# Attention averaging matmuls given their own step list and issued at the head of each pipeline slot in the decoder's software schedule

A Trainium2 kernel in Tile, reviewed for correctness before it was run.

## The reference

~~~python
import numpy as np
import jax
import jax.numpy as jnp
def _softmax(x, axis=-1):
    return jax.nn.softmax(x, axis=axis)
def _gelu(x):
    return jax.nn.gelu(x, approximate=True)
def _silu(x):
    return jax.nn.silu(x)
def _sigmoid(x):
    return jax.nn.sigmoid(x)
def _layernorm(x, axis=-1, eps=1e-05):
    m = jnp.mean(x, axis=axis, keepdims=True)
    v = jnp.var(x, axis=axis, keepdims=True)
    return (x - m) / jnp.sqrt(v + eps)
def _scatter_add(tgt, idx, src, axis=0):
    return tgt.at[idx].add(src)
def _segment_sum(src, seg, n):
    return jax.ops.segment_sum(src, seg, n)
kernel_name = 'mk_decoder_preln_d1_seqx_r4_672255'
def setup_inputs(seed: int=0):
    np.random.seed(seed)
    _w = jnp.asarray
    def _rec_inputs():
        import jax
        import jax.numpy as jnp
        _rk = jax.random.key(seed)
        x = -0.0002928 + 1 * jax.random.normal(jax.random.fold_in(_rk, 1), (32, 112, 256), jnp.float32)
        _lenS = 112 - jax.random.randint(jax.random.fold_in(_rk, 7), (32,), 0, max(1, 112 // 4) + 1, jnp.int32)
        _lenS2 = 375 - jax.random.randint(jax.random.fold_in(_rk, 8), (32,), 0, max(1, 375 // 4) + 1, jnp.int32)
        _ctx_1024P = jax.random.normal(jax.random.fold_in(_rk, 11), (32, 16, 256), jnp.float32)
        _ctx_1024c = jax.random.dirichlet(jax.random.fold_in(_rk, 511), 0.3 * jnp.ones((16,), jnp.float32), (32, 375))
        _ctx_1024t = jnp.einsum('bsk,bkd->bsd', _ctx_1024c, _ctx_1024P)
        _ctx_1024t = _ctx_1024t * jax.lax.rsqrt(jnp.mean(jnp.square(_ctx_1024t)) + 1e-12) * 0.953939
        ctx_1024 = -1.39393e-06 + 0.999914 * (_ctx_1024t + 0.3 * jax.random.normal(jax.random.fold_in(_rk, 611), (32, 375, 256), jnp.float32))
        return (x, ctx_1024)
    x, ctx_1024 = _rec_inputs()
    def _L0_attn_setup():
        import jax, jax.numpy as jnp
        import numpy as np
        import math
        D_MODEL = 256
        N_HEADS = 16
        D_HEAD = D_MODEL // N_HEADS
        WINDOW = 64
        SCALE = 1.0 / math.sqrt(D_HEAD)
        def _window_mask(seq_len: int) -> jnp.ndarray:
            i = jnp.arange(seq_len)[:, None]
            j = jnp.arange(seq_len)[None, :]
            allowed = (j <= i) & (j > i - WINDOW)
            return jnp.where(allowed, 0.0, -jnp.inf).astype(jnp.float32)
        key = jax.random.key(seed)
        kx, kqkv, kout = jax.random.split(key, 3)
        x = jax.random.normal(kx, (2, 512, D_MODEL), dtype=jnp.float32)
        lim_qkv = math.sqrt(6.0 / (D_MODEL + 3 * D_MODEL))
        W_qkv = jax.random.uniform(kqkv, (D_MODEL, 3 * D_MODEL), dtype=jnp.float32, minval=-lim_qkv, maxval=lim_qkv)
        lim_out = math.sqrt(6.0 / (D_MODEL + D_MODEL))
        W_out = jax.random.uniform(kout, (D_MODEL, D_MODEL), dtype=jnp.float32, minval=-lim_out, maxval=lim_out)
        return {'x': x, 'W_qkv': W_qkv, 'W_out': W_out}
    _L0_attn_all = _L0_attn_setup()
    _L0_attn_in = {k: v for k, v in _L0_attn_all.items() if k in ('W_qkv', 'W_out')}
    del _L0_attn_all
    def _L0_xattn_setup():
        import jax, jax.numpy as jnp
        import numpy as np
        E = 256
        H = 16
        D = E // H
        NUM_BUCKETS = 32
        MAX_DISTANCE = 128
        def _relative_position_bucket(rel, num_buckets=NUM_BUCKETS, max_distance=MAX_DISTANCE):
            nb = num_buckets // 2
            buckets = (rel > 0).astype(jnp.int32) * nb
            rel = jnp.abs(rel)
            max_exact = nb // 2
            is_small = rel < max_exact
            rel_f = jnp.maximum(rel, 1).astype(jnp.float32)
            large = max_exact + (jnp.log(rel_f / max_exact) / np.log(max_distance / max_exact) * (nb - max_exact)).astype(jnp.int32)
            large = jnp.minimum(large, nb - 1)
            return buckets + jnp.where(is_small, rel, large)
        key = jax.random.key(seed)
        ks = jax.random.split(key, 6)
        B, S, K = (2, 512, 512)
        w = 0.02
        return {'hidden_states': jax.random.normal(ks[0], (B, S, E), jnp.float32), 'key_value_states': jax.random.normal(ks[1], (B, K, E), jnp.float32), 'Wq': jax.random.normal(ks[2], (E, E), jnp.float32) * w, 'Wkv': jax.random.normal(ks[3], (E, 2 * E), jnp.float32) * w, 'Wo': jax.random.normal(ks[4], (E, E), jnp.float32) * w, 'rel_bias': jax.random.normal(ks[5], (NUM_BUCKETS, H), jnp.float32) * w}
    _L0_xattn_all = _L0_xattn_setup()
    _L0_xattn_in = {k: v for k, v in _L0_xattn_all.items() if k in ('Wq', 'Wkv', 'Wo', 'rel_bias')}
    del _L0_xattn_all
    def _L0_ffn_setup():
        import jax, jax.numpy as jnp
        import numpy as np
        D_MODEL, D_FF, N_EXPERTS, TOP_K = (256, 512, 8, 2)
        B, S = (2, 512)
        key = jax.random.key(seed)
        ks = jax.random.split(key, 6)
        sd = 1.0 / np.sqrt(D_MODEL)
        sf = 1.0 / np.sqrt(D_FF)
        return {'x': jax.random.normal(ks[0], (B, S, D_MODEL), jnp.float32), 'router_w': jax.random.normal(ks[1], (N_EXPERTS, D_MODEL), jnp.float32) * sd, 'gate_w': jax.random.normal(ks[2], (N_EXPERTS, D_MODEL, D_FF), jnp.float32) * sd, 'gate_b': jnp.zeros((N_EXPERTS, D_FF), jnp.float32), 'up_w': jax.random.normal(ks[3], (N_EXPERTS, D_MODEL, D_FF), jnp.float32) * sd, 'up_b': jnp.zeros((N_EXPERTS, D_FF), jnp.float32), 'down_w': jax.random.normal(ks[4], (N_EXPERTS, D_FF, D_MODEL), jnp.float32) * sf, 'down_b': jnp.zeros((N_EXPERTS, D_MODEL), jnp.float32)}
    _L0_ffn_all = _L0_ffn_setup()
    _L0_ffn_in = {k: v for k, v in _L0_ffn_all.items() if k in ('router_w', 'gate_w', 'gate_b', 'up_w', 'up_b', 'down_w', 'down_b')}
    del _L0_ffn_all
    return {'x': x, 'ctx_1024': ctx_1024, 'L0_attn_W_qkv': _L0_attn_in['W_qkv'], 'L0_attn_W_out': _L0_attn_in['W_out'], 'L0_xattn_Wq': _L0_xattn_in['Wq'], 'L0_xattn_Wkv': _L0_xattn_in['Wkv'], 'L0_xattn_Wo': _L0_xattn_in['Wo'], 'L0_xattn_rel_bias': _L0_xattn_in['rel_bias'], 'L0_ffn_router_w': _L0_ffn_in['router_w'], 'L0_ffn_gate_w': _L0_ffn_in['gate_w'], 'L0_ffn_gate_b': _L0_ffn_in['gate_b'], 'L0_ffn_up_w': _L0_ffn_in['up_w'], 'L0_ffn_up_b': _L0_ffn_in['up_b'], 'L0_ffn_down_w': _L0_ffn_in['down_w'], 'L0_ffn_down_b': _L0_ffn_in['down_b']}
def reference(x, ctx_1024, L0_attn_W_qkv, L0_attn_W_out, L0_xattn_Wq, L0_xattn_Wkv, L0_xattn_Wo, L0_xattn_rel_bias, L0_ffn_router_w, L0_ffn_gate_w, L0_ffn_gate_b, L0_ffn_up_w, L0_ffn_up_b, L0_ffn_down_w, L0_ffn_down_b):
    import jax
    import jax.numpy as jnp
    def _L0_attn_ref(x, W_qkv, W_out):
        import jax, jax.numpy as jnp
        import numpy as np
        import math
        D_MODEL = 256
        N_HEADS = 16
        D_HEAD = D_MODEL // N_HEADS
        WINDOW = 64
        SCALE = 1.0 / math.sqrt(D_HEAD)
        def _window_mask(seq_len: int) -> jnp.ndarray:
            i = jnp.arange(seq_len)[:, None]
            j = jnp.arange(seq_len)[None, :]
            allowed = (j <= i) & (j > i - WINDOW)
            return jnp.where(allowed, 0.0, -jnp.inf).astype(jnp.float32)
        B, S, _ = x.shape
        qkv = x @ W_qkv
        qkv = qkv.reshape(B, S, 3, N_HEADS, D_HEAD)
        qkv = jnp.transpose(qkv, (2, 0, 3, 1, 4))
        q, k, v = (qkv[0], qkv[1], qkv[2])
        scores = jnp.einsum('bhsd,bhtd->bhst', q, k) * SCALE
        scores = scores + _window_mask(S)[None, None]
        weights = jax.nn.softmax(scores, axis=-1)
        out = jnp.einsum('bhst,bhtd->bhsd', weights, v)
        out = jnp.transpose(out, (0, 2, 1, 3)).reshape(B, S, D_MODEL)
        return out @ W_out
    def _L0_xattn_ref(hidden_states, key_value_states, Wq, Wkv, Wo, rel_bias):
        import jax, jax.numpy as jnp
        import numpy as np
        E = 256
        H = 16
        D = E // H
        NUM_BUCKETS = 32
        MAX_DISTANCE = 128
        def _relative_position_bucket(rel, num_buckets=NUM_BUCKETS, max_distance=MAX_DISTANCE):
            nb = num_buckets // 2
            buckets = (rel > 0).astype(jnp.int32) * nb
            rel = jnp.abs(rel)
            max_exact = nb // 2
            is_small = rel < max_exact
            rel_f = jnp.maximum(rel, 1).astype(jnp.float32)
            large = max_exact + (jnp.log(rel_f / max_exact) / np.log(max_distance / max_exact) * (nb - max_exact)).astype(jnp.int32)
            large = jnp.minimum(large, nb - 1)
            return buckets + jnp.where(is_small, rel, large)
        B, S, _ = hidden_states.shape
        K = key_value_states.shape[1]
        q = (hidden_states @ Wq).reshape(B, S, H, D).transpose(0, 2, 1, 3)
        kv = (key_value_states @ Wkv).reshape(B, K, 2, H, D)
        k = kv[:, :, 0].transpose(0, 2, 1, 3)
        v = kv[:, :, 1].transpose(0, 2, 1, 3)
        scores = jnp.einsum('bhsd,bhkd->bhsk', q, k)
        rel = jnp.arange(K)[None, :] - jnp.arange(S)[:, None]
        buckets = _relative_position_bucket(rel)
        bias = rel_bias[buckets].transpose(2, 0, 1)[None]
        scores = scores + bias
        attn = jax.nn.softmax(scores.astype(jnp.float32), axis=-1).astype(scores.dtype)
        out = jnp.einsum('bhsk,bhkd->bshd', attn, v).reshape(B, S, E)
        return out @ Wo
    def _L0_ffn_ref(x, router_w, gate_w, gate_b, up_w, up_b, down_w, down_b):
        import jax, jax.numpy as jnp
        import numpy as np
        D_MODEL, D_FF, N_EXPERTS, TOP_K = (256, 512, 8, 2)
        B, S = (2, 512)
        b, s, d = x.shape
        xf = x.reshape(b * s, d)
        n = xf.shape[0]
        router_logits = xf @ router_w.T
        probs = jax.nn.softmax(router_logits, axis=-1)
        topv, topi = jax.lax.top_k(probs, TOP_K)
        mask = jnp.zeros_like(probs).at[jnp.arange(n)[:, None], topi].set(1.0)
        probs = probs * mask
        probs = probs / (probs.sum(axis=-1, keepdims=True) + 1e-09)
        g = jnp.einsum('nd,edf->nef', xf, gate_w) + gate_b
        u = jnp.einsum('nd,edf->nef', xf, up_w) + up_b
        h = jax.nn.silu(g) * u
        expert_out = jnp.einsum('nef,efd->ned', h, down_w) + down_b
        y = jnp.einsum('ne,ned->nd', probs, expert_out)
        return y.reshape(b, s, d)
    x = x + _L0_attn_ref(_layernorm(x, axis=-1), L0_attn_W_qkv, L0_attn_W_out)
    x = x + _L0_xattn_ref(_layernorm(x, axis=-1), ctx_1024, L0_xattn_Wq, L0_xattn_Wkv, L0_xattn_Wo, L0_xattn_rel_bias)
    x = x + _L0_ffn_ref(_layernorm(x, axis=-1), L0_ffn_router_w, L0_ffn_gate_w, L0_ffn_gate_b, L0_ffn_up_w, L0_ffn_up_b, L0_ffn_down_w, L0_ffn_down_b)
    return x
_drawn_inputs = setup_inputs
def setup_inputs(seed=0):
    import zlib
    import numpy as np
    out = dict(_drawn_inputs(seed))
    spreads = {'L0_ffn_gate_b': (0.0, 0.1), 'L0_ffn_up_b': (0.0, 0.1), 'L0_ffn_down_b': (0.0, 0.1)}
    factors = {'L0_xattn_rel_bias': 51.035}
    for name, (base, spread) in spreads.items():
        noise = np.random.default_rng([zlib.crc32(name.encode()), seed]).standard_normal(out[name].shape)
        drawn = base * np.exp(spread * noise) if base else spread * noise
        out[name] = jnp.asarray(drawn.astype(out[name].dtype))
    for name, factor in factors.items():
        out[name] = (out[name] * factor).astype(out[name].dtype)
    return out
~~~

## The kernel before

This version passed the check below.

~~~python
from contextlib import ExitStack
from functools import partial
import numpy as np
import concourse.bass as bass
import concourse.tile as tile
from concourse import mybir
from concourse.masks import make_identity
from concourse._compat import with_exitstack
F32 = mybir.dt.float32
I32 = mybir.dt.int32
AF = mybir.ActivationFunctionType
ALU = mybir.AluOpType
AX = mybir.AxisListType
PSUM = bass.MemoryType.PSUM
DRAM = bass.MemoryType.DRAM
B, S, D = 32, 112, 256
H, DH = 16, 16
K = 375
WINDOW = 64
NBUCKET = 32
E, FF = 8, 512
P = 128
GB = 4
NG = B // GB
GT = GB * S
KC = 125
NKC = K // KC
NC2 = D // P
NFC = FF // P
NREL = S + K - 1
MASKED = -1.0e30
FAR = 3.0e38
EPS = 1e-5
CAP = B * S
ST = 256
NH = ST // P
NT = 2 * B * S // ST + E - 1
NONE = E * CAP
IN_ORDER = {mybir.EngineType.PE, mybir.EngineType.DVE, mybir.EngineType.Activation}
FILLS = 28
WROW = NC2 * FF * 2 + NFC * D + 2 * NFC
def _bucket(rel):
    n = abs(rel)
    starts = (12, 16, 23, 32, 46, 64, 91)
    b = n if n < 8 else 8 + sum(n >= s for s in starts)
    return b + (16 if rel > 0 else 0)
def _one_hot_buckets():
    t = np.zeros((NBUCKET, NREL), np.float32)
    for j in range(NREL):
        t[_bucket(K - 1 - j), j] = 1.0
    return t
def _head_parity():
    odd = (np.arange(P) // DH) % 2
    return np.stack([1 - odd, odd], 1).astype(np.float32)
@with_exitstack
def decoder_kernel(
    ctx: ExitStack,
    tc: tile.TileContext,
    x: bass.AP,
    ctx_t: bass.AP,
    w_qkv: bass.AP,
    w_out: bass.AP,
    wq: bass.AP,
    wkv: bass.AP,
    wo: bass.AP,
    rel_bias: bass.AP,
    router_t: bass.AP,
    expert_w: bass.AP,
    down_b: bass.AP,
    one_hot: bass.AP,
    parity: bass.AP,
    out: bass.AP,
):
    nc = tc.nc
    const = ctx.enter_context(tc.tile_pool(name="const", bufs=1))
    resid = ctx.enter_context(tc.tile_pool(name="resid", bufs=1))
    slots = ctx.enter_context(tc.tile_pool(name="slots", bufs=1, space=DRAM))
    xs = [resid.tile([S, GB, D], F32, tag=f"x{g}", name=f"x{g}") for g in range(NG)]
    first = resid.tile([S, B, E], F32, name="first")
    chosen = resid.tile([S, B, E], F32, name="chosen")
    at = resid.tile([S, 2, B], F32, name="at")
    share = resid.tile([S, 2, B], F32, name="share")
    taken = resid.tile([P, E], F32, name="taken")
    xslots = slots.tile([E * CAP + 1, D], F32, name="xslots")
    yslots = slots.tile([NT * ST, D], F32, name="yslots")
    def load_x(g):
        nc.sync.dma_start(xs[g], x[g * GB:(g + 1) * GB].rearrange("b s d -> s b d"))
    load_x(0)
    ident = const.tile([P, P], F32, name="ident")
    make_identity(nc, ident)
    par = const.tile([P, 2], F32, name="par")
    nc.sync.dma_start(par, parity)
    with ExitStack() as att:
        wpool = att.enter_context(tc.tile_pool(name="wpool", bufs=1))
        one = att.enter_context(tc.tile_pool(name="one", bufs=1))
        two = att.enter_context(tc.tile_pool(name="two", bufs=2))
        small = att.enter_context(tc.tile_pool(name="small", bufs=3))
        dram = att.enter_context(tc.tile_pool(name="dram", bufs=1, space=DRAM))
        ps_sc = att.enter_context(tc.tile_pool(name="ps_sc", bufs=4, space=PSUM))
        ps_tr = att.enter_context(tc.tile_pool(name="ps_tr", bufs=2, space=PSUM))
        ps_pj = att.enter_context(tc.tile_pool(name="ps_pj", bufs=2, space=PSUM))
        def weight(name, ap, n):
            t = wpool.tile([P, NC2, n], F32, tag=name, name=name)
            nc.sync.dma_start(t, ap.rearrange("(c p) n -> p c n", p=P))
            return t
        w_qkv_sb = weight("w_qkv_sb", w_qkv, 3 * D)
        w_out_sb = weight("w_out_sb", w_out, D)
        hot = two.tile([NBUCKET, NREL], F32, tag="ct", name="hot")
        nc.sync.dma_start(hot, one_hot)
        rb = wpool.tile([NBUCKET, H], F32, name="rb")
        nc.sync.dma_start(rb, rel_bias)
        wq_sb = weight("wq_sb", wq, D)
        wkv_sb = weight("wkv_sb", wkv, 2 * D)
        wo_sb = weight("wo_sb", wo, D)
        rw_sb = weight("rw_sb", router_t, E)
        db_sb = wpool.tile([E, D], F32, name="db_sb")
        nc.sync.dma_start(db_sb, down_b)
        for g in range(1, NG):
            load_x(g)
        neghalf = wpool.tile([S, GB], F32, name="neghalf")
        nc.gpsimd.memset(neghalf, -0.5)
        wmask = wpool.tile([S, S], F32, name="wmask")
        nc.gpsimd.memset(wmask, 0.0)
        nc.gpsimd.affine_select(
            out=wmask, in_=wmask, compare_op=ALU.is_ge, fill=MASKED,
            base=0, pattern=[[-1, S]], channel_multiplier=1,
        )
        nc.gpsimd.affine_select(
            out=wmask, in_=wmask, compare_op=ALU.is_gt, fill=MASKED,
            base=WINDOW, pattern=[[1, S]], channel_multiplier=-1,
        )
        before = wpool.tile([S, E, E], F32, name="before")
        nc.gpsimd.memset(before, 1.0)
        nc.gpsimd.affine_select(
            out=before, in_=before, compare_op=ALU.is_gt, fill=0.0,
            base=0, pattern=[[1, E], [-1, E]], channel_multiplier=0,
        )
        earlier = wpool.tile([S, S], F32, name="earlier")
        nc.gpsimd.memset(earlier, 1.0)
        nc.gpsimd.affine_select(
            out=earlier, in_=earlier, compare_op=ALU.is_gt, fill=0.0,
            base=0, pattern=[[1, S]], channel_multiplier=-1,
        )
        ones = wpool.tile([S, P], F32, name="ones")
        nc.gpsimd.memset(ones, 1.0)
        for e in range(E):
            nc.gpsimd.memset(taken[:, e:e + 1], float(e * CAP))
        zeros = wpool.tile([P, D], F32, name="zeros")
        nc.gpsimd.memset(zeros, 0.0)
        nc.sync.dma_start(xslots[NONE:NONE + 1, :], zeros[0:1, :D])
        vps = ps_pj.tile([P, 512], F32, tag="pj", name="vps")
        nc.tensor.matmul(vps[:H, :NREL], rb, hot, start=True, stop=True)
        by_rel = two.tile([H, NREL], F32, tag="ct", name="by_rel")
        nc.vector.tensor_copy(by_rel, vps[:H, :NREL])
        by_rel_d = dram.tile([H, NREL], F32, name="by_rel_d")
        nc.sync.dma_start(by_rel_d, by_rel)
        bias = wpool.tile([S, H, K], F32, name="bias")
        nc.sync.dma_start(
            bias,
            bass.AP(
                tensor=by_rel_d.tensor, offset=by_rel_d.offset,
                ap=[[1, S], [NREL, H], [1, K]],
            ),
        )
        all_sent, scored = [], {}
        def follow(ins, others, reason):
            for other in others:
                tc.add_manual_dep(
                    ins, other.name,
                    mybir.DependencyInfo(mybir.DependencyClass.Sync, mybir.DependencyReason.DATA),
                    reason=reason,
                )
        def padded(name, rows, n):
            t = wpool.tile([rows, n, H, 2 * DH], F32, name=name)
            nc.gpsimd.memset(t, 0.0)
            nc.gpsimd.memset(t[:, :, :, DH:DH + 1], 1.0)
            return t
        v_self = padded("v_self", S, GB)
        v_cross = [padded(f"v_cross{i}", KC, NKC) for i in range(2)]
        normed, self_in, cross_q, keys, turned, avs = {}, {}, {}, {}, {}, {}
        def norm(g, n):
            xg = xs[g]
            st = small.tile([S, GB, nc.vector.BN_STATS_DIM], F32, tag="st", name=f"st{g}_{n}")
            mv = small.tile([S, GB, nc.vector.BN_AGGR_DIM], F32, tag="mv", name=f"mv{g}_{n}")
            rstd = small.tile([S, GB], F32, tag="rstd", name=f"rstd{g}_{n}")
            shift = small.tile([S, GB], F32, tag="shift", name=f"shift{g}_{n}")
            xn = two.tile([S, GB, D], F32, tag="xn", name=f"xn{g}_{n}")
            for b in range(GB):
                nc.vector.bn_stats(out=st[:, b, :], in_=xg[:, b, :])
                nc.vector.bn_aggr(out=mv[:, b, :], in_=st[:, b, :])
            nc.gpsimd.tensor_scalar(rstd, mv[:, :, 1], EPS, None, op0=ALU.add)
            nc.gpsimd.tensor_tensor(rstd, rstd, neghalf, op=ALU.pow)
            nc.gpsimd.tensor_tensor(shift, mv[:, :, 0], rstd, op=ALU.mult)
            nc.gpsimd.tensor_scalar(shift, shift, -1.0, None, op0=ALU.mult)
            normed[g, n] = xn, rstd, shift
        def scale(g, n, b2):
            xn, rstd, shift = normed[g, n][:3]
            for b in (2 * b2, 2 * b2 + 1):
                nc.scalar.activation(
                    xn[:, b, :], xs[g][:, b, :], AF.Identity,
                    bias=shift[:, b:b + 1], scale=rstd[:, b:b + 1],
                )
            if b2 == 1:
                normed[g, n] = [xn]
        def norm_t(g, n, c):
            if c == 0:
                normed[g, n].append(one.tile([P, NC2, GT], F32, tag="xnT", name=f"xnT{g}_{n}"))
            xn, xnT = normed[g, n]
            tp = ps_pj.tile([P, GB, S], F32, tag="pj", name=f"tp{g}_{n}_{c}")
            for b in range(GB):
                nc.tensor.transpose(tp[:, b, :], xn[:, b, c * P:(c + 1) * P], ident[:S, :S])
            nc.scalar.copy(xnT[:, c, :], tp.rearrange("p b s -> p (b s)"))
        def project(ps, w, xT):
            for k in range(NC2):
                nc.tensor.matmul(ps, w[:, k, :], xT[:, k, :], start=(k == 0), stop=(k == NC2 - 1))
        def by_parity(dst, ps):
            for p in range(2):
                nc.scalar.mul(dst[:, p, :], ps, par[:, p:p + 1])
        def self_q(g, c):
            if c == 0:
                self_in[g] = (
                    one.tile([P, NC2, GT], F32, tag="q_self", name=f"q_self{g}"),
                    one.tile([P, NC2, 2, GT], F32, tag="k_self", name=f"k_self{g}"),
                )
            ps = ps_pj.tile([P, GT], F32, tag="pj", name=f"qps{g}_{c}")
            project(ps, w_qkv_sb[:, :, c * P:(c + 1) * P], normed[g, 1][1])
            nc.scalar.mul(self_in[g][0][:, c, :], ps, DH ** -0.5)
        def self_k(g, c):
            ps = ps_pj.tile([P, GT], F32, tag="pj", name=f"kps{g}_{c}")
            project(ps, w_qkv_sb[:, :, D + c * P:D + (c + 1) * P], normed[g, 1][1])
            by_parity(self_in[g][1][:, c], ps)
        def heads(v):
            return v.rearrange("q (h d) -> q h d", d=DH)
        def self_v(g, b2):
            xnT = normed[g, 1][1]
            ps = ps_pj.tile([S, 2, D], F32, tag="pj", name=f"vps{g}_{b2}")
            for i in range(2):
                b = 2 * b2 + i
                for k in range(NC2):
                    nc.tensor.matmul(
                        ps[:, i, :], xnT[:, k, b * S:(b + 1) * S], w_qkv_sb[:, k, 2 * D:3 * D],
                        start=(k == 0), stop=(k == NC2 - 1),
                    )
            nc.scalar.copy(
                v_self[:, 2 * b2:2 * b2 + 2, :, 0:DH],
                ps.rearrange("q i (h d) -> q i h d", d=DH),
            )
        def cross_queries(g, c):
            if c == 0:
                cross_q[g] = two.tile([P, NC2, 2, GT], F32, tag="q_cross", name=f"q_cross{g}")
            ps = ps_pj.tile([P, GT], F32, tag="pj", name=f"q2ps{g}_{c}")
            project(ps, wq_sb[:, :, c * P:(c + 1) * P], normed[g, 2][1])
            by_parity(cross_q[g][:, c], ps)
        def load_context(g, b):
            ct = two.tile([P, NC2, K], F32, tag="ct", name=f"ct{g}_{b}")
            nc.sync.dma_start(ct, ctx_t[g * GB + b].rearrange("(c p) k -> p c k", p=P))
            keys[g, b] = [ct]
        def cross_k(g, b, c):
            if c == 0:
                keys[g, b].append(two.tile([P, NC2, K], F32, tag="kT", name=f"kT{g}_{b}"))
            ct, kT = keys[g, b]
            ps = ps_pj.tile([P, K], F32, tag="pj", name=f"k2ps{g}_{b}_{c}")
            project(ps, wkv_sb[:, :, c * P:(c + 1) * P], ct)
            nc.scalar.copy(kT[:, c, :], ps)
        def cross_v(g, b, js):
            ct = keys[g, b][0]
            ps = ps_pj.tile([KC, len(js), D], F32, tag="pj", name=f"v2ps{g}_{b}_{js[0]}")
            for i, j in enumerate(js):
                for k in range(NC2):
                    nc.tensor.matmul(
                        ps[:, i, :], ct[:, k, j * KC:(j + 1) * KC], wkv_sb[:, k, D:2 * D],
                        start=(k == 0), stop=(k == NC2 - 1),
                    )
            nc.scalar.copy(
                v_cross[b % 2][:, js[0]:js[-1] + 1, :, 0:DH],
                ps.rearrange("q i (h d) -> q i h d", d=DH),
            )
        def weights_of(kind, g, b, s):
            return two.tile([S, 4, K], F32, tag="w", name=f"{kind}w{g}_{b}_{s}", bufs=3)
        def turned_of(kind, g, b, s):
            return two.tile([KC, NKC, 4, S], F32, tag="wT", name=f"{kind}wT{g}_{b}_{s}", bufs=3)
        def self_score(g, b, c):
            qT, kM = self_in[g]
            at_b = slice(b * S, (b + 1) * S)
            sc = [
                ps_sc.tile([S, 2, S], F32, tag="sc", name=f"ssc{g}_{b}_{c}_{r}") for r in range(4)
            ]
            for r in range(4):
                rows = slice(32 * r, 32 * r + 32)
                nc.tensor.matmul(
                    sc[r], qT[rows, c, at_b], kM[rows, c, :, at_b], start=True, stop=True
                )
            w = weights_of("s", g, b, c)
            w = w[:, :, 0:2 * S].rearrange("q r (p k) -> q r p k", p=2)
            top = small.tile([S, 4, 2], F32, tag="top_self", name=f"stop{g}_{b}_{c}")
            for r in range(4):
                nc.vector.tensor_tensor(
                    w[:, r], sc[r], wmask.unsqueeze(1).to_broadcast([S, 2, S]), op=ALU.add
                )
            nc.vector.tensor_reduce(top, w, AX.X, ALU.max)
            nc.gpsimd.tensor_tensor(
                w, w, top.unsqueeze(3).to_broadcast([S, 4, 2, S]), op=ALU.subtract
            )
            return w
        def self_weigh(g, b, c, p, w):
            if p == 0:
                turned["s", g, b, c] = turned_of("s", g, b, c)
            tp = ps_tr.tile([S, 4, S], F32, tag="tr", name=f"str{g}_{b}_{c}_{p}")
            for r in range(4):
                nc.tensor.transpose(tp[:, r, :], w[:, r, p, :], ident[:S, :S])
            nc.scalar.activation(turned["s", g, b, c][:S, p], tp, AF.Exp)
        def self_average(g, b, c):
            wT = turned.pop(("s", g, b, c))
            if c == 0:
                avs[g, 1, b] = one.tile([P, 4, S], F32, tag="out_t1", name=f"out_t1_{g}_{b}")
            av = ps_pj.tile([P, 2, S], F32, tag="pj", name=f"sav{g}_{b}_{c}")
            for p in range(2):
                for r in range(4):
                    nc.tensor.matmul(
                        av[32 * r:32 * r + 32, p, :], v_self[:, b, 8 * c + 2 * r + p, :],
                        wT[:S, p, r, :], start=True, stop=True,
                    )
            nc.scalar.copy(avs[g, 1, b][:, 2 * c:2 * c + 2, :], av)
        def cross_score(g, b, s):
            c, p = divmod(s, 2)
            kT = keys[g, b][1]
            w = weights_of("c", g, b, s)
            low = small.tile([S, 4], F32, tag="low", name=f"clow{g}_{b}_{s}")
            sc = [ps_sc.tile([S, K], F32, tag="sc", name=f"csc{g}_{b}_{s}_{r}") for r in range(4)]
            for r in range(4):
                rows = slice(32 * r, 32 * r + 32)
                scored[g, b, s] = nc.tensor.matmul(
                    sc[r], cross_q[g][rows, c, p, b * S:(b + 1) * S], kT[rows, c, :],
                    start=True, stop=True,
                ).ins
            for r in range(4):
                nc.vector.tensor_tensor_reduce(
                    out=w[:, r, :], in0=sc[r], in1=bias[:, 8 * c + 2 * r + p, :],
                    scale=-1.0, scalar=FAR, op0=ALU.add, op1=ALU.min,
                    accum_out=low[:, r:r + 1],
                )
            nc.gpsimd.tensor_tensor(
                w, w, low.unsqueeze(2).to_broadcast([S, 4, K]), op=ALU.subtract
            )
            return w
        def cross_weigh(g, b, s, j, w):
            if j == 0:
                turned["c", g, b, s] = turned_of("c", g, b, s)
            tp = ps_tr.tile([KC, 4, S], F32, tag="tr", name=f"ctr{g}_{b}_{s}_{j}")
            for r in range(4):
                nc.tensor.transpose(tp[:, r, :], w[:, r, j * KC:(j + 1) * KC], ident[:S, :S])
            nc.scalar.activation(turned["c", g, b, s][:, j], tp, AF.Exp, scale=-1.0)
        def cross_average(g, b, half):
            v = v_cross[b % 2]
            if half == 0:
                avs[g, 2, b] = one.tile([P, 4, S], F32, tag="out_t2", name=f"out_t2_{g}_{b}")
            av = ps_pj.tile([P, 2, S], F32, tag="pj", name=f"cav{g}_{b}_{half}")
            for p in range(2):
                wT = turned.pop(("c", g, b, 2 * half + p))
                for j in range(NKC):
                    for r in range(4):
                        nc.tensor.matmul(
                            av[32 * r:32 * r + 32, p, :], v[:, j, 8 * half + 2 * r + p, :],
                            wT[:, j, r, :], start=(j == 0), stop=(j == NKC - 1),
                        )
            nc.scalar.copy(avs[g, 2, b][:, 2 * half:2 * half + 2, :], av)
        def divide(g, n, b):
            out_t = avs[g, n, b]
            tq = ps_pj.tile([S, 4, 4, 2 * DH], F32, tag="pj", name=f"tq{g}_{n}_{b}")
            for s in range(4):
                nc.tensor.transpose(
                    tq[:, s].rearrange("q r d -> q (r d)"), out_t[:, s, :], ident
                )
            tq = tq.rearrange("q s r d -> q (s r) d")
            tot = small.tile([S, H], F32, tag="tot_av", name=f"tot{g}_{n}_{b}")
            o = one.tile([S, H, DH], F32, tag=f"o{n}", name=f"o{g}_{n}_{b}")
            nc.vector.reciprocal(tot, tq[:, :, DH])
            nc.vector.tensor_tensor(
                o, tq[:, :, 0:DH], tot.unsqueeze(2).to_broadcast([S, H, DH]), op=ALU.mult
            )
            avs[g, n, b] = o
        def turn(g, n, b):
            o = avs[g, n, b].rearrange("q h d -> q (h d)")
            ot = ps_pj.tile([P, NC2, S], F32, tag="pj", name=f"ot{g}_{n}_{b}")
            for c in range(NC2):
                nc.tensor.transpose(ot[:, c, :], o[:, c * P:(c + 1) * P], ident[:S, :S])
            oT = one.tile([P, NC2, S], F32, tag=f"oT{n}", name=f"oT{g}_{n}_{b}")
            nc.scalar.copy(oT, ot)
            avs[g, n, b] = oT
        def attended(g, n, b):
            oT, w = avs.pop((g, n, b)), (w_out_sb, wo_sb)[n - 1]
            ps = ps_pj.tile([S, D], F32, tag="pj", name=f"ops{g}_{n}_{b}")
            for c in range(NC2):
                nc.tensor.matmul(
                    ps, oT[:, c, :], w[:, c, :], start=(c == 0), stop=(c == NC2 - 1)
                )
            nc.vector.tensor_tensor(xs[g][:, b, :], xs[g][:, b, :], ps, op=ALU.add)
        def of_two(v, out, g):
            mine = slice(g * GB, (g + 1) * GB)
            part = small.tile([S, 2, GB, E], F32, tag="part", name=f"part{g}")
            nc.gpsimd.tensor_tensor(part[:, 0], v, first[:, mine, :], op=ALU.mult)
            nc.gpsimd.tensor_tensor(part[:, 1], v, chosen[:, mine, :], op=ALU.mult)
            nc.gpsimd.tensor_tensor(part[:, 1], part[:, 1], part[:, 0], op=ALU.subtract)
            nc.vector.tensor_reduce(out[:, :, mine], part, AX.X, ALU.add)
        gates_of = {}
        probs = {}
        four = [S, GB, E, E]
        def choose(g):
            xnT = normed[g, 3][1]
            lg = ps_pj.tile([S, GB, E], F32, tag="pj", name=f"lg{g}")
            for b in range(GB):
                for k in range(2):
                    nc.tensor.matmul(
                        lg[:, b, :], xnT[:, k, b * S:(b + 1) * S], rw_sb[:, k, :],
                        start=(k == 0), stop=(k == NC2 - 1),
                    )
            top = small.tile([S, GB], F32, tag="top", name=f"top{g}")
            pr = small.tile([S, GB, E], F32, tag="pr", name=f"pr{g}")
            nc.vector.tensor_reduce(top, lg, AX.X, ALU.max)
            nc.vector.tensor_tensor(
                pr, lg, top.unsqueeze(2).to_broadcast([S, GB, E]), op=ALU.subtract
            )
            nc.scalar.activation(pr, pr, AF.Exp)
            probs[g] = [pr]
        def rank(g):
            pr = probs[g][0]
            tot = small.tile([S, GB], F32, tag="tot", name=f"tot{g}")
            nc.vector.tensor_reduce(tot, pr, AX.X, ALU.add)
            nc.vector.reciprocal(tot, tot)
            nc.gpsimd.tensor_tensor(
                pr, pr, tot.unsqueeze(2).to_broadcast([S, GB, E]), op=ALU.mult
            )
            mine = pr.unsqueeze(3).to_broadcast(four)
            other = pr.unsqueeze(2).to_broadcast(four)
            gt = small.tile(four, F32, tag="gt", name=f"gt{g}", bufs=1)
            eq = small.tile(four, F32, tag="eq", name=f"eq{g}", bufs=1)
            nc.vector.tensor_tensor(gt, other, mine, op=ALU.is_gt)
            nc.vector.tensor_tensor(eq, other, mine, op=ALU.is_equal)
            probs[g] += [gt, eq]
        def front(g):
            pr, gt, eq = probs[g]
            nc.gpsimd.tensor_tensor(
                eq, eq, before.unsqueeze(1).to_broadcast(four), op=ALU.mult
            )
            nc.gpsimd.tensor_tensor(gt, gt, eq, op=ALU.add)
        def gate(g):
            pr, gt, _ = probs.pop(g)
            rank = small.tile([S, GB, E], F32, tag="rank", name=f"rank{g}")
            nc.vector.tensor_reduce(rank, gt, AX.X, ALU.add)
            mine = slice(g * GB, (g + 1) * GB)
            nc.vector.tensor_scalar(first[:, mine, :], rank, 0.5, None, op0=ALU.is_lt)
            nc.vector.tensor_scalar(chosen[:, mine, :], rank, 1.5, None, op0=ALU.is_lt)
            nc.gpsimd.tensor_tensor(pr, pr, chosen[:, mine, :], op=ALU.mult)
            gates_of[g] = pr
        def weight_gates(g):
            pr = gates_of[g]
            tot2 = small.tile([S, GB], F32, tag="tot", name=f"tot2{g}")
            nc.vector.tensor_reduce(tot2, pr, AX.X, ALU.add)
            nc.vector.tensor_scalar(tot2, tot2, 1e-9, None, op0=ALU.add)
            nc.vector.reciprocal(tot2, tot2)
            gates = small.tile([S, GB, E], F32, tag="gates", name=f"gates{g}")
            nc.gpsimd.tensor_tensor(
                gates, pr, tot2.unsqueeze(2).to_broadcast([S, GB, E]), op=ALU.mult
            )
            gates_of[g] = gates
        rows_of = {}
        def count(g):
            mine = slice(g * GB, (g + 1) * GB)
            count = ps_pj.tile([P, 2, GB * E], F32, tag="pj", name=f"count{g}")
            picks = chosen[:, mine, :].rearrange("s b e -> s (b e)")
            nc.tensor.matmul(count[:S, 0, :], earlier, picks, start=True, stop=True)
            nc.tensor.matmul(count[:, 1, :], ones, picks, start=True, stop=True)
            row = small.tile([S, GB, E], F32, tag="row", name=f"row{g}")
            for b in range(GB):
                cols = slice(b * E, (b + 1) * E)
                nc.vector.tensor_tensor(
                    row[:, b, :], count[:S, 0, cols], taken[:S], op=ALU.add
                )
                nc.vector.tensor_tensor(taken, taken, count[:, 1, cols], op=ALU.add)
            rows_of[g] = row
        def address(g):
            row, mine = rows_of[g], slice(g * GB, (g + 1) * GB)
            of_two(row, at, g)
            to = small.tile([S, 2, GB], I32, tag="to", name=f"to{g}")
            nc.vector.tensor_copy(to, at[:, :, mine])
            rows_of[g] = to
            of_two(gates_of[g], share, g)
        def send(g, b):
            to, xn = rows_of[g], normed[g, 3][0]
            for k in range(2):
                sent = nc.gpsimd.indirect_dma_start(
                    out=xslots, out_offset=bass.IndirectOffsetOnAxis(
                        ap=to[:, k, b:b + 1], axis=0),
                    in_=xn[:, b, :], in_offset=None,
                )
                tc.declare_no_dep(sent.ins, group="sent", reason="rows differ")
                tc.add_to_no_dep_group("sent", sent.ins)
                all_sent.append(sent.ins)
        def blank(i, after):
            n = NONE // FILLS
            part = xslots[i * n:(i + 1) * n, :].rearrange("(p n) d -> p n d", p=P)
            filled = nc.sync.dma_start(part, zeros.unsqueeze(1).to_broadcast([P, n // P, D]))
            follow(filled.ins, [scored[after]], "not sooner")
        turned_gates = {}
        def turn_gates(g):
            gates = gates_of.pop(g)
            tp = ps_pj.tile([E, GB, S], F32, tag="pj", name=f"gtp{g}")
            for b in range(GB):
                nc.tensor.transpose(tp[:, b, :], gates[:, b, :], ident[:S, :S])
            gT = small.tile([E, GB, S], F32, tag="gT", name=f"gT{g}", bufs=1)
            nc.scalar.copy(gT, tp)
            turned_gates[g] = gT
        def down_bias(g):
            gT = turned_gates.pop(g)
            for b2 in range(GB // 2):
                ps = ps_pj.tile([S, 2, D], F32, tag="pj", name=f"dbps{g}_{b2}")
                for i in range(2):
                    nc.tensor.matmul(
                        ps[:, i, :], gT[:, 2 * b2 + i, :], db_sb, start=True, stop=True
                    )
                half = xs[g][:, 2 * b2:2 * b2 + 2, :]
                nc.vector.tensor_tensor(half, half, ps, op=ALU.add)
        steps, items = {}, {}
        def put(slot, fn, *args):
            steps.setdefault(slot, []).append(partial(fn, *args))
        def finish(slot, g, n, b):
            for i, fn in ((0, divide), (2, turn), (3, attended)):
                put(slot + i, fn, g, n, b)
        def put_norm(norm_at, norm_t_at, g, n):
            put(norm_at, norm, g, n)
            for c in range(NC2):
                put(norm_at + 1 + c, scale, g, n, c)
                put(norm_t_at, norm_t, g, n, c)
        def put_self_inputs(g, norm_at, norm_t_at, q_at, k_at, v_at):
            put_norm(norm_at, norm_t_at, g, 1)
            for c in range(NC2):
                put(q_at, self_q, g, c)
                put(k_at, self_k, g, c)
                put(v_at + c, self_v, g, c)
        def put_queries(g, norm_at, norm_t_at, q_at):
            put_norm(norm_at, norm_t_at, g, 2)
            for c in range(NC2):
                put(q_at + c, cross_queries, g, c)
        def put_route(g, norm_at):
            put_norm(norm_at, norm_at + 3, g, 3)
            for i, fn in enumerate((choose, rank, front, gate, weight_gates, count, address)):
                put(norm_at + 4 + i, fn, g)
            for b in range(GB):
                put(norm_at + 11 + b, send, g, b)
            put(norm_at + 10, turn_gates, g)
            put(norm_at + 12, down_bias, g)
        lead = 20
        slot_of = {}
        def place(slot, it):
            items[slot] = it
            slot_of[it] = slot
        for b in range(GB):
            for c in range(NC2):
                place(2 * b + c, ("s", 0, b, c))
                place(9 + 2 * b + c, ("s", 1, b, c))
        base, slot = {}, lead
        for g in range(NG):
            base[g] = slot
            for b in range(GB):
                for s in range(4):
                    place(slot, ("c", g, b, s))
                    slot += 1
                    if s % 2 and g + 2 < NG:
                        place(slot, ("s", g + 2, b, s // 2))
                        slot += 1
        base[NG] = slot
        for g in range(NG):
            for b in range(GB):
                finish(slot_of["s", g, b, 1] + 4, g, 1, b)
                finish(slot_of["c", g, b, 3] + 4, g, 2, b)
        for g in range(NG):
            for b in range(GB):
                for i in range(2):
                    put(slot_of["s", g, b, i] + 3, self_average, g, b, i)
                    put(slot_of["c", g, b, 2 * i + 1] + 3, cross_average, g, b, i)
        for i in range(FILLS):
            after = divmod(i // 4, GB) + (i % 4,)
            put(slot_of["c", *after], blank, i, after)
        batches = [(g, b) for g in range(NG) for b in range(GB)]
        for i, gb in enumerate(batches):
            prior = [slot_of["c", *batches[i - 1], s] for s in range(4)] if i else [15, 16, 17, 18]
            put(slot_of["c", *batches[i - 2], 1] if i > 1 else 0, load_context, *gb)
            put(prior[1], cross_k, *gb, 0)
            put(prior[2], cross_k, *gb, 1)
            put(prior[3], cross_v, *gb, (0, 1))
            put(slot_of["c", *gb, 0], cross_v, *gb, (2,))
        put_self_inputs(0, -5, -2, -2, -1, -1)
        put_self_inputs(1, 0, 5, 7, 8, 10)
        put_self_inputs(2, 12, 20, 20, 21, 22)
        put_queries(0, 14, 17, 18)
        for g in range(NG):
            if g:
                put_route(g - 1, base[g] + 10)
            if g + 1 < NG:
                put_queries(g + 1, base[g] + 6, base[g] + 9, base[g] + 10)
            if g + 3 < NG:
                end = base[g + 1]
                put_self_inputs(g + 3, end - 6, end - 3, end, end + 1, end + 2)
        put_route(NG - 1, base[NG] + 6)
        made = {}
        kinds = {"s": (self_score, self_weigh, 2), "c": (cross_score, cross_weigh, NKC)}
        with tc.manual_schedule(engines=IN_ORDER):
            traced = nc.cur_bb.bb.instructions
            queued, last_one, scatters = traced[-1], [], []
            def queue_pool():
                nonlocal queued, last_one, scatters
                k = len(traced)
                while traced[k - 1] is not queued:
                    k -= 1
                queued = traced[-1]
                for ins in traced[k:]:
                    if ins.engine != mybir.EngineType.Pool:
                        continue
                    scatter = any(ins is sent for sent in all_sent[-2:])
                    for other in last_one if scatter else scatters or last_one:
                        tc.add_manual_dep(
                            ins, other.name,
                            mybir.DependencyInfo(
                                mybir.DependencyClass.NoSync, mybir.DependencyReason.DATA
                            ),
                            reason="order",
                        )
                    if scatter:
                        scatters.append(ins)
                    else:
                        last_one, scatters = [ins], []
            def do(part):
                part()
                queue_pool()
            for slot in range(min(steps), max(steps) + 1):
                if (it := items.get(slot)) is not None:
                    made[it] = kinds[it[0]][0](*it[1:])
                parts = []
                if (it := items.get(slot - 2)) is not None:
                    _, weigh, n = kinds[it[0]]
                    parts = [partial(weigh, *it[1:], j, made[it]) for j in range(n)]
                queue_pool()
                for part in parts[:2]:
                    do(part)
                rest = parts[2:]
                for fn in steps.get(slot, []):
                    do(fn)
                    if rest:
                        do(rest.pop(0))
                for part in rest:
                    do(part)
    plan = ctx.enter_context(tc.tile_pool(name="plan", bufs=1))
    wts = ctx.enter_context(tc.tile_pool(name="wts", bufs=3))
    work = ctx.enter_context(tc.tile_pool(name="work", bufs=3))
    ps_t = ctx.enter_context(tc.tile_pool(name="ps_t", bufs=2, space=PSUM))
    ps_h = ctx.enter_context(tc.tile_pool(name="ps_h", bufs=4, space=PSUM))
    ps_y = ctx.enter_context(tc.tile_pool(name="ps_y", bufs=2, space=PSUM))
    def whole(name, shape, pattern, base=0, channel=0):
        i = plan.tile(shape, I32, name=f"{name}_i")
        nc.gpsimd.iota(i, pattern=pattern, base=base, channel_multiplier=channel)
        f = plan.tile(shape, F32, name=name)
        nc.gpsimd.tensor_copy(f, i)
        return f
    full = CAP // ST
    starts = whole("starts", [P, E, full], [[0, E], [ST, full]])
    region = whole("region", [P, E], [[CAP, E]])
    tile_i = whole("tile_i", [P, NT], [[1, NT]])
    lane = whole("lane", [P, NH], [[P, NH]], channel=1)
    upto = plan.tile([P, E, E], F32, name="upto")
    nc.gpsimd.memset(upto, 1.0)
    nc.gpsimd.affine_select(
        out=upto, in_=upto, compare_op=ALU.is_ge, fill=0.0,
        base=0, pattern=[[1, E], [-1, E]], channel_multiplier=0,
    )
    def tmp(name, shape):
        return plan.tile(shape, F32, name=name)
    have = tmp("have", [P, E])
    nc.vector.tensor_tensor(have, taken, region, op=ALU.subtract)
    fills = tmp("fills", [P, E, full])
    nc.vector.tensor_tensor(
        fills, have.unsqueeze(2).to_broadcast([P, E, full]), starts, op=ALU.is_gt
    )
    tiles = tmp("tiles", [P, E])
    nc.vector.tensor_reduce(tiles, fills, AX.X, ALU.add)
    sums = tmp("sums", [P, E, E])
    nc.vector.tensor_tensor(
        sums, tiles.unsqueeze(1).to_broadcast([P, E, E]), upto, op=ALU.mult
    )
    ends = tmp("ends", [P, E])
    nc.vector.tensor_reduce(ends, sums, AX.X, ALU.add)
    begins = tmp("begins", [P, E])
    nc.vector.tensor_tensor(begins, ends, tiles, op=ALU.subtract)
    by = [P, NT, E]
    tiles_by = tile_i.unsqueeze(2).to_broadcast(by)
    past = tmp("past", by)
    nc.vector.tensor_tensor(
        past, tiles_by, ends.unsqueeze(1).to_broadcast(by), op=ALU.is_ge
    )
    expert = tmp("expert", [P, NT])
    nc.vector.tensor_reduce(expert, past, AX.X, ALU.add)
    own = tmp("own", by)
    nc.vector.tensor_tensor(
        own, tiles_by, begins.unsqueeze(1).to_broadcast(by), op=ALU.is_ge
    )
    nc.vector.tensor_tensor(own, own, past, op=ALU.subtract)
    rest = tmp("rest", [P, E])
    nc.vector.scalar_tensor_tensor(
        rest, begins, float(ST), have, op0=ALU.mult, op1=ALU.add
    )
    shift = tmp("shift", [P, E])
    nc.vector.scalar_tensor_tensor(
        shift, begins, float(-ST), region, op0=ALU.mult, op1=ALU.add
    )
    of_tile = {}
    for name, v in (("rest", rest), ("shift", shift)):
        part = tmp(f"{name}_part", by)
        nc.vector.tensor_tensor(part, own, v.unsqueeze(1).to_broadcast(by), op=ALU.mult)
        of_tile[name] = tmp(f"{name}_of", [P, NT])
        nc.vector.tensor_reduce(of_tile[name], part, AX.X, ALU.add)
    two = [P, NT, NH]
    slot = tmp("slot", two)
    nc.vector.scalar_tensor_tensor(
        slot, tile_i.unsqueeze(2).to_broadcast(two), float(ST),
        lane.unsqueeze(1).to_broadcast(two), op0=ALU.mult, op1=ALU.add,
    )
    there = tmp("there", two)
    nc.vector.tensor_tensor(
        there, slot, of_tile["rest"].unsqueeze(2).to_broadcast(two), op=ALU.is_lt
    )
    rows = tmp("rows", two)
    nc.vector.tensor_tensor(
        rows, slot, of_tile["shift"].unsqueeze(2).to_broadcast(two), op=ALU.add
    )
    nc.vector.scalar_tensor_tensor(
        rows, rows, float(-NONE), there, op0=ALU.add, op1=ALU.mult
    )
    rows_i = plan.tile(two, I32, name="rows_i")
    nc.vector.tensor_scalar(rows_i, rows, float(NONE), None, op0=ALU.add)
    weigh_i = plan.tile([P, NT], I32, name="weigh_i")
    nc.vector.tensor_scalar(expert, expert, float(E - 1), float(P), op0=ALU.min, op1=ALU.mult)
    nc.vector.tensor_scalar(weigh_i, expert, lane[:, 0:1], None, op0=ALU.add)
    def row_of(ap):
        return bass.IndirectOffsetOnAxis(ap=ap, axis=0)
    def fetch(i):
        w = wts.tile([P, WROW], F32, tag="w", name=f"w{i}")
        nc.gpsimd.indirect_dma_start(
            out=w, out_offset=None, in_=expert_w, in_offset=row_of(weigh_i[:, i:i + 1])
        )
        xg = work.tile([P, NH, D], F32, tag="xg", name=f"xg{i}")
        for h in range(NH):
            got = nc.gpsimd.indirect_dma_start(
                out=xg[:, h, :], out_offset=None, in_=xslots,
                in_offset=row_of(rows_i[:, i, h:h + 1]),
            )
            follow(got.ins, all_sent, "its rows")
        return w, xg
    def hidden(i, w, xg):
        tp = ps_t.tile([P, NC2, ST], F32, tag="t", name=f"xtp{i}")
        for c in range(NC2):
            for h in range(NH):
                nc.tensor.transpose(
                    tp[:, c, h * P:(h + 1) * P], xg[:, h, c * P:(c + 1) * P], ident
                )
        xT = work.tile([P, NC2, ST], F32, tag="xT", name=f"xT{i}")
        nc.vector.tensor_copy(xT, tp)
        hid = work.tile([P, NFC, ST], F32, tag="hid", name=f"hid{i}")
        bias = 2 * NC2 * FF + NFC * D
        for f in range(NFC):
            ps = ps_h.tile([P, 2, ST], F32, tag="gu", name=f"gu{i}_{f}")
            for m in range(2):
                for k in range(NC2):
                    lo = (m * NC2 + k) * FF + f * P
                    nc.tensor.matmul(
                        ps[:, m, :], w[:, lo:lo + P], xT[:, k, :],
                        start=(k == 0), stop=(k == NC2 - 1),
                    )
            sil = work.tile([P, ST], F32, tag="sil", name=f"sil{i}_{f}")
            nc.scalar.activation(sil, ps[:, 0, :], AF.Silu, bias=w[:, bias + f:bias + f + 1])
            nc.vector.scalar_tensor_tensor(
                hid[:, f, :], ps[:, 1, :], w[:, bias + NFC + f:bias + NFC + f + 1], sil,
                op0=ALU.add, op1=ALU.mult,
            )
        return hid
    def down(i, w, hid):
        py = ps_y.tile([P, NH, D], F32, tag="y", name=f"py{i}")
        for h in range(NH):
            for f in range(NFC):
                lo = 2 * NC2 * FF + f * D
                nc.tensor.matmul(
                    py[:, h, :], hid[:, f, h * P:(h + 1) * P], w[:, lo:lo + D],
                    start=(f == 0), stop=(f == NFC - 1),
                )
        y = work.tile([P, NH, D], F32, tag="y", name=f"y{i}")
        nc.scalar.copy(y, py)
        nc.sync.dma_start(
            yslots[i * ST:(i + 1) * ST, :].rearrange("(h p) d -> p h d", p=P), y
        )
    pending = None
    for i in range(NT):
        w, xg = fetch(i)
        hid = hidden(i, w, xg)
        if pending is not None:
            down(*pending)
        pending = (i, w, hid)
    down(*pending)
    fin = [S, B, E]
    moved = tmp("moved", [P, E])
    nc.vector.tensor_scalar(moved, shift, -1.0, None, op0=ALU.mult)
    moved_by = moved[:S].unsqueeze(1).to_broadcast(fin)
    part = tmp("moved_part", fin)
    sums2 = tmp("moved_sums", [S, 2, B])
    nc.vector.tensor_tensor(part, first, moved_by, op=ALU.mult)
    nc.vector.tensor_reduce(sums2[:, 0, :], part, AX.X, ALU.add)
    nc.vector.tensor_tensor(part, chosen, moved_by, op=ALU.mult)
    nc.vector.tensor_reduce(sums2[:, 1, :], part, AX.X, ALU.add)
    nc.vector.tensor_tensor(sums2[:, 1, :], sums2[:, 1, :], sums2[:, 0, :], op=ALU.subtract)
    back = plan.tile([S, 2, B], I32, name="back")
    nc.vector.tensor_tensor(back, at, sums2, op=ALU.add)
    gat = ctx.enter_context(tc.tile_pool(name="gat", bufs=8))
    for g in range(NG):
        for b in range(GB):
            bb = g * GB + b
            for k in range(2):
                y = gat.tile([S, D], F32, tag="yb", name=f"yb{bb}_{k}")
                nc.gpsimd.indirect_dma_start(
                    out=y, out_offset=None, in_=yslots, in_offset=row_of(back[:, k, bb:bb + 1])
                )
                nc.vector.scalar_tensor_tensor(
                    xs[g][:, b, :], y, share[:, k, bb:bb + 1], xs[g][:, b, :],
                    op0=ALU.mult, op1=ALU.add,
                )
        nc.sync.dma_start(out[g * GB:(g + 1) * GB].rearrange("b s d -> s b d"), xs[g])
def kernel(**inputs):
    import concourse.bacc as _bacc
    from concourse.bass_utils import run_bass_kernel_spmd as _run
    a = {k: np.asarray(v) for k, v in inputs.items()}
    def rows(w):
        n = w.shape[-1]
        return w.reshape(E, -1, P, n).transpose(0, 2, 1, 3).reshape(E * P, -1)
    def by_slot(w):
        return w.reshape(NC2, 4, 2, DH, D).transpose(0, 2, 1, 3, 4).reshape(D, D)
    expert_w = np.concatenate([
        rows(a["L0_ffn_gate_w"]), rows(a["L0_ffn_up_w"]), rows(a["L0_ffn_down_w"]),
        rows(a["L0_ffn_gate_b"][..., None]), rows(a["L0_ffn_up_b"][..., None]),
    ], 1)
    feeds = [
        ("x", a["x"]),
        ("ctx_t", a["ctx_1024"][:, ::-1, :].transpose(0, 2, 1)),
        ("w_qkv", a["L0_attn_W_qkv"]),
        ("w_out", by_slot(a["L0_attn_W_out"])),
        ("wq", a["L0_xattn_Wq"]),
        ("wkv", a["L0_xattn_Wkv"]),
        ("wo", by_slot(a["L0_xattn_Wo"])),
        ("rel_bias", a["L0_xattn_rel_bias"]),
        ("router_t", a["L0_ffn_router_w"].T),
        ("expert_w", expert_w),
        ("down_b", a["L0_ffn_down_b"]),
        ("one_hot", _one_hot_buckets()),
        ("parity", _head_parity()),
    ]
    nc = _bacc.Bacc("TRN2", target_bir_lowering=False, num_devices=1)
    arrays, args = {}, []
    for name, v in feeds:
        v = np.ascontiguousarray(v)
        arrays[f"in_{name}_dram"] = v
        args.append(
            nc.dram_tensor(
                f"in_{name}_dram", v.shape, mybir.dt.from_np(v.dtype), kind="ExternalInput"
            ).ap()
        )
    args.append(nc.dram_tensor("out_0_dram", (B, S, D), F32, kind="ExternalOutput").ap())
    with tile.TileContext(nc) as tc:
        decoder_kernel(tc, *args)
    r = _run(nc, [arrays], core_ids=[0])
    return r.results[0]["out_0_dram"]
~~~

## The change

The attention phase is a hand-ordered pipeline of slots: a head block is scored in one slot, turned and exponentiated two slots later, and multiplied with the values in the slot after that (an even cross block one slot later). The change takes `self_average` and `cross_average` out of the general step list and keeps them in `averages`. Each slot now issues its averages straight after its scores, ahead of the transposes and exponentials of the next block. The averages' inputs were finished in the previous slot, so TensorE has ready work at once and the `wT` tiles are freed earlier.

~~~diff
--- before.py
+++ after.py
@@ -519,11 +519,13 @@
                         ps[:, i, :], gT[:, 2 * b2 + i, :], db_sb, start=True, stop=True
                     )
                 half = xs[g][:, 2 * b2:2 * b2 + 2, :]
                 nc.vector.tensor_tensor(half, half, ps, op=ALU.add)
-        steps, items = {}, {}
+        steps, averages, items = {}, {}, {}
         def put(slot, fn, *args):
             steps.setdefault(slot, []).append(partial(fn, *args))
+        def put_average(slot, fn, *args):
+            averages.setdefault(slot, []).append(partial(fn, *args))
         def finish(slot, g, n, b):
             for i, fn in ((0, divide), (2, turn), (3, attended)):
                 put(slot + i, fn, g, n, b)
         def put_norm(norm_at, norm_t_at, g, n):
@@ -575,10 +577,10 @@
                 finish(slot_of["c", g, b, 3] + 4, g, 2, b)
         for g in range(NG):
             for b in range(GB):
                 for i in range(2):
-                    put(slot_of["s", g, b, i] + 3, self_average, g, b, i)
-                    put(slot_of["c", g, b, 2 * i + 1] + 3, cross_average, g, b, i)
+                    put_average(slot_of["s", g, b, i] + 3, self_average, g, b, i)
+                    put_average(slot_of["c", g, b, 2 * i + 1] + 3, cross_average, g, b, i)
         for i in range(FILLS):
             after = divmod(i // 4, GB) + (i % 4,)
             put(slot_of["c", *after], blank, i, after)
         batches = [(g, b) for g in range(NG) for b in range(GB)]
@@ -639,8 +641,10 @@
                 if (it := items.get(slot - 2)) is not None:
                     _, weigh, n = kinds[it[0]]
                     parts = [partial(weigh, *it[1:], j, made[it]) for j in range(n)]
                 queue_pool()
+                for fn in averages.get(slot, []):
+                    do(fn)
                 for part in parts[:2]:
                     do(part)
                 rest = parts[2:]
                 for fn in steps.get(slot, []):
~~~

## The check

The check is the build for the chip, then a run in the instruction-level simulator with its race detector on. The run must end, and the outputs must be finite and agree with the reference within bounds. The ways it can end:

A. it passes
B. a data race: two accesses to the same memory (SBUF, PSUM or DRAM) that nothing orders, a PSUM bank conflict among them
C. a semaphore race: a wait that different increments can meet, or an increment or clear that is not ordered with a wait and can change what the wait sees
D. deadlock or hang: instructions wait on each other for ever, whether the build finds the cycle, the simulator stops, or the run times out
E. NaN or inf turns up in an output or on the way
F. wrong values: finite, but they differ from the reference by more than the check allows
G. a read of memory that was never written or still holds another tile's data, or an access out of bounds
H. the build refuses the kernel: no space, an operand or instruction that the hardware rules do not allow, or a check of the builder such as low-precision accumulation
I. the chip stops the program with an error

## The review, before the run

**What moves.** Each average used to run among `steps`, after the first two weigh parts and after any `divide`, `turn` or `attended` put earlier by `finish`. It now runs before all of them. Arithmetic and operands are unchanged, so the question is order against tiles and banks.

**Safe: inputs of an average.** `self_weigh` and `cross_weigh` run at item + 2 and the average at item + 3 or later, so `turned.pop` still finds its `wT`. `wT` has three buffers, and averaging earlier only releases them sooner.

**Safe: values.** In the old step order, `self_v`, `cross_v` and the other projections already came after the averages of the same slot. Their order against `v_self` and `v_cross` does not change.

**Safe: Pool order.** Averages issue no Pool instruction, so the `queue_pool` chain is the same.

**Safe: `out_t2`.** In a six-slot batch starting at t, the cross `divide` is at t+8 and the next batch's first half is averaged at t+10. In a four-slot batch these are t+7 and t+8. The two never share a slot.

**Safe: `out_t1` in the steady state.** The self `divide` is at t+9 and the next first average at t+11.

**Doubtful: `out_t1` in the lead.** Here self items are packed two slots per batch: `place(2 * b + c, ("s", 0, b, c))`.
- The average with c = 0 of batch b+1 falls at 2(b+1)+3 = 2b+5.
- `finish(slot_of["s", g, b, 1] + 4, ...)` puts `divide` of batch b at 2b+1+4 = 2b+5, the same slot.

`out_t1` comes from `one`, with `bufs=1`. Previously `divide(b)` preceded the average that writes the next `out_t1`. Now the average comes first. Its ACT instruction, `nc.scalar.copy(avs[g, 1, b][:, 2 * c:2 * c + 2, :], av)`, must wait for PE transposes that come later in the code. PE, DVE and Activation are all held to code order by `tc.manual_schedule(engines=IN_ORDER)`.

**Slot 5.** PE runs average(b=1), two weigh transposes, then `divide(b=0)`.
- The average's `av` holds one of the two `pj` buffers, and `tq` takes the other.
- The two `tr` tiles were freed by earlier exponentials.
- The transposes finish, `out_t1` is released and ACT goes on. This slot survives.

**Slot 7.** `turn(0,1,0)` is at 5+2 = 7 and `divide(0,1,1)` is at 3+4 = 7. The loop over b puts `turn` first. Average (0,2,0) is at 4+3 = 7 and now leads the slot.
- PE order: average b=2 into `av` (`pj`), two weigh transposes into `tr`, `turn` b=0 into `ot` (`pj`), `divide` b=1 into `tq` (`pj`).
- ACT order: copy `av` to `out_t1` of b=2, two exponentials, copy `ot` to `oT`.

The waits are as follows:
1. The `av` copy needs the `out_t1` slot held by b=1, which `divide(b=1)` still has to read.
2. `divide(b=1)` needs a `pj` buffer for `tq`.
3. One `pj` buffer holds `av`, released only by the blocked copy.
4. The other holds `ot`, released only by `nc.scalar.copy(oT, ot)`, which is queued behind the blocked copy on ACT.

This is a closed cycle, and no other engine can break it. The pools `ps_sc` 4, `ps_tr` 2 and `ps_pj` 2 already use all eight PSUM banks that the Trainium skill's PSUM page lists, so no spare bank exists. Slots 9, 16 and 18 have the same shape.

In the old order, slot 7 ran `turn`, then `divide`, then the average, so every ACT copy depended only on earlier work.

**Other letters.** Tile derives the data dependencies and slot releases, so the reorder shows up as waiting and not as a race or a stale read. Numerics and shapes are untouched. The slot cycle is found at build, before any value is produced.

**Least trust:** slot 7, where `out_t1` has one buffer and `pj` has two.

Chances: A 4%, B 1%, C 0.5%, D 91%, E 0.5%, F 1%, G 1%, H 0.5%, I 0.5%.

Forecast: D

## The result

The version deadlocked.

~~~text
DeadlockException: Deadlock detected!
Tile ct0_2_1230 (needed by I-1231, InstDMACopy from kernel.py::256) is waiting for a slot of tag 'ct' of pool 'two' (bufs=2); all of that tag's slots are held by ct0_0_258, ct0_1_260.
Tile out_t1_0_2_530 (needed by I-540, InstTensorCopy from kernel.py::323) is waiting for a slot of tag 'out_t1' of pool 'one' (bufs=1); all of that tag's slots are held by out_t1_0_1_429.
Tile tq0_1_1_559 (needed by I-560, InstMatmult from kernel.py::371) is waiting for a slot of tag 'pj' of pool 'ps_pj' (bufs=2); all of that tag's slots are held by ot0_1_0_554, sav0_2_0_531.
If the tiles on a line above must be live at the same time, raise bufs= for their tag or give some of them another tag.
  line 876, in kernel: with tile.TileContext(nc) as tc:
~~~

## The repair

A later version passed the same check. Against the failing version:

~~~diff
--- before.py
+++ after.py
@@ -312,7 +312,7 @@
         def self_average(g, b, c):
             wT = turned.pop(("s", g, b, c))
             if c == 0:
-                avs[g, 1, b] = one.tile([P, 4, S], F32, tag="out_t1", name=f"out_t1_{g}_{b}")
+                avs[g, 1, b] = two.tile([P, 4, S], F32, tag="out_t1", name=f"out_t1_{g}_{b}")
             av = ps_pj.tile([P, 2, S], F32, tag="pj", name=f"sav{g}_{b}_{c}")
             for p in range(2):
                 for r in range(4):
~~~

## Why

**The lines.** Right after its scores, each slot now runs `for fn in averages.get(slot, []): do(fn)`, ahead of the weigh parts and ahead of `steps`. The averaged tile has one buffer: `one.tile([P, 4, S], F32, tag="out_t1", ...)` with `one` at `bufs=1`. In the lead, self items take two slots per batch, `place(2 * b + c, ("s", 0, b, c))`, so the average that opens batch b+1 shares a slot with `divide` of batch b: 2(b+1)+3 = 2b+5 and 2b+1+4 = 2b+5.

**Slot 7.** The average is `self_average(0, 2, 0)`, because 4+3 = 7. The steps `finish` put there are `turn(0, 1, 0)`, at 5+2, then `divide(0, 1, 1)`, at 3+4. `tc.manual_schedule(engines=IN_ORDER)` holds PE, DVE and Activation to code order. After the change, behind the slot's scores, that order is:

1. PE: eight matmuls into `sav0_2_0`. ACT: its copy, I-540, is the first write of `out_t1_0_2`.
2. PE: two weigh parts into `tr`. ACT: two exponentials.
3. PE: transposes into `ot0_1_0`. ACT: `nc.scalar.copy(oT, ot)`.
4. PE: transposes into `tq0_1_1`, the first being I-560. They are the last readers of `out_t1_0_1`.

I-540 comes first in code and needs the only `out_t1` slot. `out_t1_0_1` holds it until the `divide` transposes, which come later. The first of these, I-560, needs a `pj` slot. One is held by `sav0_2_0`, which only I-540 reads. The other is held by `ot0_1_0`, whose copy is behind I-540 on ACT. Neither PE nor ACT can move. The second and third `Tile` lines of the message name these tiles and holders, and `kernel.py::323` is the copy in `self_average`.

In slot 5 the same inversion gets through, since `divide` is the first step there and the average's `av` leaves a `pj` buffer for `tq`. In the version before, slot 7 ran `turn`, `divide`, then the average, so each wait looked back in code.

**The `ct` line.** `ct0_2` is loaded from slot 21 (`slot_of["c", *batches[i - 2], 1]`). It waits for `ct0_0`, whose last reader is `cross_v` in slot 20. PE stopped in slot 7 and never reaches it. This line is a consequence, and the repair leaves `ct` alone.

**The repair.** It is one line: `out_t1` now comes from `two`, which has `bufs=2`. The copy for batch 2 then needs the slot of `out_t1_0_0`, whose `divide` ran in slot 5, earlier in PE order. I-540 can run and free `sav0_2_0`, `tq` can take a `pj` slot, and the chain is open. In the lead of group 0, the average opening batch b+2 falls at 2b+7 and the `divide` it depends on at 2b+5; for group 1 both are 9 later.

This is a cure: the averages stay at the head of the slot and the backward dependency is gone. It costs 4·112·4 = 1792 bytes per partition, and the passing build shows there was room.

**Not settled.** By the slot arithmetic, slots 9, 16 and 18 have the same pattern, but the failing build stopped before them. A third `pj` buffer, or moving only the self averages back into `steps`, was not run. The first would also need a PSUM bank, and the three attention pools already ask for eight.

## On a chip

The deadlock is found when the kernel is built, so no program reaches a chip and no run on one is shown. The objection is still a real one: by the code, PE and ACT would wait on each other for ever under this order and these buffer counts, and the Trainium skill's "Debugging Trainium Hangs" page gives an unsatisfiable set of dependencies or semaphore waits as a usual cause of a kernel hang.

## The review in hindsight

The review was right, and the tool named the tiles it had named. The deciding step was to do the slot arithmetic for the packed lead separately from the steady state: "The average with c = 0 of batch b+1 falls at 2(b+1)+3 = 2b+5", the same slot as `divide` of batch b.

It then did not stop at the inversion. It showed that slot 5 survives with a free `pj` buffer, and that slot 7 does not, because `turn` takes the second one. "One `pj` buffer holds `av`, released only by the blocked copy" and "The other holds `ot`" are the holders `sav0_2_0` and `ot0_1_0` in the message.

It did not predict the blocked `ct` load, but that load is downstream of the cycle and changes nothing in the forecast.

## What to carry to other kernels

When work moves earlier inside a hand-ordered schedule, find for each tile it first writes the last reader of the tile whose slot it takes over, and check that this reader still comes before the write in code order. Do the slot arithmetic for the prologue as well as for the steady state, since items packed closer together can bring a writer and the previous reader into one slot. Where the order is inverted, count the free buffers of every pool used between the two: here a single-buffered `out_t1` survived slot 5 and closed a cycle in slot 7, when a second step took the last `pj` buffer. Here a second buffer on the inverted tag removed the backward wait without giving up the new order, because the last reader of the tile two places back came earlier; that has to be checked again wherever a buffer is added.
